# A change to a kernel

A Trainium2 kernel in Tile. Each change is traced through the code before it is run; then its result is given, and at the end why.

## The inputs

From the reference program:

~~~python
kernel_name = 'mk_gnn_resnorm_d1_gnn_r8_99b27d'
_drawn_inputs = setup_inputs
def setup_inputs(seed: int=0):
    np.random.seed(seed)
    _w = jnp.asarray
    def _rec_inputs():
        import jax
        import jax.numpy as jnp
        _gk = jax.random.key(seed)
        x = -0.0003713 + 1 * jax.random.normal(jax.random.fold_in(_gk, 1), (6250, 128), jnp.float32)
        _s = jax.random.randint(jax.random.fold_in(_gk, 2), (100000,), 0, 6250, jnp.int32)
        _d = jax.random.randint(jax.random.fold_in(_gk, 3), (100000,), 0, 6250, jnp.int32)
        _loop = jnp.arange(6250, dtype=jnp.int32)
        src = jnp.concatenate([_s, _d, _loop])
        dst = jnp.concatenate([_d, _s, _loop])
        _o = jnp.argsort(dst, stable=True)
        src = src[_o]
        dst = dst[_o]
        edge_attr_128 = 5.93493e-05 + 1.00006 * jax.random.normal(jax.random.fold_in(_gk, 11), (206250, 128), jnp.float32)
        return (x, src, dst, edge_attr_128)
    x, src, dst, edge_attr_128 = _rec_inputs()
    def _L0_gnn_setup():
        import jax, jax.numpy as jnp
        import numpy as np
        N_NODES = 12500
        N_EDGES = 75000
        HIDDEN = 128
        key = jax.random.key(seed)
        ks = jax.random.split(key, 12)
        s = 0.05
        x = jax.random.normal(ks[0], (N_NODES, HIDDEN), dtype=jnp.float32)
        edge_index = jax.random.randint(ks[1], (2, N_EDGES), 0, N_NODES, dtype=jnp.int64)
        edge_features = jax.random.normal(ks[2], (N_EDGES, HIDDEN), dtype=jnp.float32)
        global_feat = jax.random.normal(ks[3], (1, HIDDEN), dtype=jnp.float32)
        W_c = jax.random.normal(ks[4], (3 * HIDDEN, HIDDEN), dtype=jnp.float32) * s
        b_c = jnp.zeros((HIDDEN,), dtype=jnp.float32)
        W1 = jax.random.normal(ks[5], (HIDDEN, HIDDEN), dtype=jnp.float32) * s
        b1 = jnp.zeros((HIDDEN,), dtype=jnp.float32)
        W2 = jax.random.normal(ks[6], (HIDDEN, HIDDEN), dtype=jnp.float32) * s
        b2 = jnp.zeros((HIDDEN,), dtype=jnp.float32)
        W3 = jax.random.normal(ks[7], (HIDDEN, HIDDEN), dtype=jnp.float32) * s
        b3 = jnp.zeros((HIDDEN,), dtype=jnp.float32)
        return {'x': x, 'edge_index': edge_index, 'edge_features': edge_features, 'global_feat': global_feat, 'W_c': W_c, 'b_c': b_c, 'W1': W1, 'b1': b1, 'W2': W2, 'b2': b2, 'W3': W3, 'b3': b3}
    _L0_gnn_all = _L0_gnn_setup()
    _L0_gnn_in = {k: v for k, v in _L0_gnn_all.items() if k in ('global_feat', 'W_c', 'b_c', 'W1', 'b1', 'W2', 'b2', 'W3', 'b3')}
    del _L0_gnn_all
    return {'x': x, 'src': src, 'dst': dst, 'edge_attr_128': edge_attr_128, 'L0_gnn_global_feat': _L0_gnn_in['global_feat'], 'L0_gnn_W_c': _L0_gnn_in['W_c'], 'L0_gnn_b_c': _L0_gnn_in['b_c'], 'L0_gnn_W1': _L0_gnn_in['W1'], 'L0_gnn_b1': _L0_gnn_in['b1'], 'L0_gnn_W2': _L0_gnn_in['W2'], 'L0_gnn_b2': _L0_gnn_in['b2'], 'L0_gnn_W3': _L0_gnn_in['W3'], 'L0_gnn_b3': _L0_gnn_in['b3']}
def setup_inputs(seed=0):
    import zlib
    import numpy as np
    out = dict(_drawn_inputs(seed))
    spreads = {'L0_gnn_b_c': (0.0, 0.8),
     'L0_gnn_b1': (0.0, 0.8),
     'L0_gnn_b2': (0.0, 0.303),
     'L0_gnn_b3': (0.0, 0.1)}
    factors = {}
    for name, (base, spread) in spreads.items():
        noise = np.random.default_rng([zlib.crc32(name.encode()), seed]).standard_normal(out[name].shape)
        drawn = base * np.exp(spread * noise) if base else spread * noise
        out[name] = jnp.asarray(drawn.astype(out[name].dtype))
    for name, factor in factors.items():
        out[name] = (out[name] * factor).astype(out[name].dtype)
    return out
~~~

## The kernel

This version passes the check below.

~~~python
from contextlib import ExitStack
import concourse.bass as bass
import concourse.tile as tile
from concourse import mybir
from concourse._compat import with_exitstack
F32 = mybir.dt.float32
BF16 = mybir.dt.bfloat16
I32 = mybir.dt.int32
U8 = mybir.dt.uint8
AF = mybir.ActivationFunctionType
ALU = mybir.AluOpType
DVE = mybir.EngineType.DVE
PSUM = bass.MemoryType.PSUM
P = 128
BL = 2 * P
LOAD_COLS = 10
EPS = 1e-5
GROUPS = ((40, 1), (120, 2), (200, 4), (240, 4), (240, 4), (240, 4), (212, 4), (140, 2), (88, 2),
          (44, 1))
CHUNK_ROWS = 1024
PLACES = 3
DIRECT = 48
SET = 12
WIDE = 512
QUAD = 2
FILL = 4
POS_COLS = 20
PART_COLS = 60
AHEAD = (0.75, 0.95, 0.9, 0.75)
LEAD = 3
TABLES = 6
NO_SYNC = mybir.DependencyInfo(mybir.DependencyClass.NoSync, mybir.DependencyReason.SCHED_ONLY)
@with_exitstack
def kernel_body(
    ctx: ExitStack,
    tc: tile.TileContext,
    x: bass.AP,
    src: bass.AP,
    edge_attr: bass.AP,
    global_feat: bass.AP,
    w_c: bass.AP,
    b_c: bass.AP,
    w1: bass.AP,
    b1: bass.AP,
    w2: bass.AP,
    b2: bass.AP,
    w3: bass.AP,
    b3: bass.AP,
    out: bass.AP,
):
    nc = tc.nc
    N, D = x.shape
    E = edge_attr.shape[0]
    assert D == P and E >= P
    NB = N // BL + 1
    T, R = divmod(E, P)
    TC = T + (R > 0)
    W = D + 1
    groups = []
    ND = min(DIRECT, T) // QUAD * QUAD
    c0 = ND
    for size, sub in GROUPS:
        c1 = min(TC, c0 + size)
        if c1 > c0:
            nsc = ((c1 - c0) * P + NB * (sub * P - 1)) // (sub * P)
            groups.append((c0, c1, sub, nsc))
        c0 = c1
    assert c0 == TC
    G = len(groups)
    assert all(nsc * sub * P <= 1 << 16 for _, _, sub, nsc in groups)
    NSC_MAX = max(g[3] for g in groups)
    C_MAX = max(g[1] - g[0] for g in groups)
    const = ctx.enter_context(tc.tile_pool(name="const", bufs=1))
    dram = ctx.enter_context(tc.tile_pool(name="dram", bufs=1, space=bass.MemoryType.DRAM))
    iota_f = const.tile([P, WIDE], F32, name="iota_f")
    nc.gpsimd.iota(iota_f, pattern=[[1, WIDE]], base=0, channel_multiplier=0,
                   allow_small_or_imprecise_dtypes=True)
    part_f = const.tile([P, 1], F32, name="part_f")
    nc.gpsimd.iota(part_f, pattern=[[0, 1]], base=0, channel_multiplier=1,
                   allow_small_or_imprecise_dtypes=True)
    ones = const.tile([P, P], F32, name="ones")
    nc.vector.memset(ones, 1.0)
    ones_h = const.tile([P, P], BF16, name="ones_h")
    nc.vector.memset(ones_h, 1.0)
    upto_h = const.tile([P, P], BF16, name="upto_h")
    nc.vector.tensor_scalar(upto_h, iota_f[:, :P], part_f, -1.0, op0=ALU.is_le, op1=ALU.mult)
    scale_h = const.tile([2, P], BF16, name="scale_h")
    nc.vector.memset(scale_h, 1.0)
    nc.vector.memset(scale_h[:1, :], 256.0)
    pick = const.tile([2, 2], F32, name="pick")
    nc.vector.tensor_scalar(pick, iota_f[:2, :2], part_f[:2], None, op0=ALU.is_equal)
    ident = const.tile([P, P], F32, name="ident")
    nc.vector.tensor_scalar(ident, iota_f[:, :P], part_f, None, op0=ALU.is_equal)
    sums_t = const.tile([P, NB * BL], F32, name="sums_t")
    c_bias = const.tile([P, 1], F32, name="c_bias")
    wc_sb = const.tile([P, 3, D], F32, name="wc_sb")
    w_sb = {n: const.tile([P, D], F32, name=f"{n}_sb") for n in ("w1", "w2", "w3")}
    cols = const.tile([P, 4], F32, name="cols")
    b3_row = const.tile([1, D], F32, name="b3_row")
    z_x = const.tile([P, N], F32, name="z_x")
    fold = const.tile([P, 2, D], F32, name="fold")
    z_bias = const.tile([P, 1], F32, name="z_bias")
    neg_b2 = const.tile([P, 1], F32, name="neg_b2")
    b3_all = const.tile([P, D], F32, name="b3_all")
    rows_of = [nsc * sub * P for _, _, sub, nsc in groups]
    places = [dram.tile([max(rows_of[i::PLACES]), W], F32, name=f"place{i}")
              for i in range(min(G, PLACES))]
    place_of = [g % PLACES for g in range(G)]
    filled_to = [0] * len(places)
    put = {"last": None, "todo": []}
    def put_dma(engine, out, in_):
        ins = engine.dma_start(out, in_).ins
        if put["last"] is not None:
            tc.add_manual_dep(ins, put["last"].name, NO_SYNC, reason="one order of all transfers")
        put["last"] = ins
    def rows_dma(out, in_):
        for _ in range(2):
            if put["todo"]:
                put["todo"].pop(0)()
        put_dma(nc.sync, out, in_)
    def sync_dma(out, in_):
        put_dma(nc.sync, out, in_)
    def node_rows_of(pool, n0, n, bufs=2):
        t = pool.tile([P, 4, D], F32, name="x_sb", bufs=bufs)
        if n // P:
            sync_dma(t[:, :n // P, :],
                             x[n0:n0 + n // P * P, :].rearrange("(b p) d -> p b d", p=P))
        if n % P:
            sync_dma(t[:n % P, n // P, :], x[n0 + n // P * P:n0 + n, :])
        return t
    with ExitStack() as phase:
        keep = phase.enter_context(tc.tile_pool(name="keep", bufs=1))
        per = phase.enter_context(tc.tile_pool(name="per", bufs=2))
        hots_p = phase.enter_context(tc.tile_pool(name="in_block", bufs=4))
        rows_p = phase.enter_context(tc.tile_pool(name="rows", bufs=LEAD + 2))
        chunks_p = phase.enter_context(tc.tile_pool(name="chunks", bufs=4))
        direct_p = phase.enter_context(tc.tile_pool(name="direct", bufs=1))
        hots = phase.enter_context(tc.tile_pool(name="hots", bufs=2))
        ps = phase.enter_context(tc.tile_pool(name="ps", bufs=1, space=PSUM))
        iota_ps = ps.tile([P, BL], F32, name="iota_ps")
        nc.vector.tensor_copy(iota_ps, iota_f[:, :BL])
        src_i = keep.tile([P, TC], I32, name="src_i")
        block = keep.tile([P, TC], BF16, name="block")
        low = keep.tile([P, TC], F32, name="low")
        chunk_i = keep.tile([NB, NSC_MAX], F32, name="chunk_i")
        fill = keep.tile([P, FILL * W], F32, name="fill")
        def whole_nodes(c0, c1):
            n = c1 - c0
            part = src_i[:, c0:c1]
            node = per.tile([P, C_MAX], F32, name="node", bufs=1)[:, :n]
            wrap = per.tile([P, C_MAX], F32, name="wrap", bufs=1)[:, :n]
            nc.vector.tensor_copy(node, part)
            nc.vector.tensor_scalar(wrap, node, 0.0, float(N), op0=ALU.is_lt, op1=ALU.mult)
            nc.vector.tensor_add(node, node, wrap)
            nc.vector.tensor_scalar(node, node, -1.0, float(N), op0=ALU.max, op1=ALU.min)
            nc.vector.tensor_scalar(wrap, node, 0.0, float(N + 1), op0=ALU.is_lt, op1=ALU.mult)
            nc.vector.tensor_add(part, node, wrap)
            return part, node, wrap
        def node_codes(c0, c1):
            n = c1 - c0
            part, node, wrap = whole_nodes(c0, c1)
            part_i = wrap.bitcast(I32)
            nc.vector.tensor_scalar(part_i, part, BL.bit_length() - 1, None, op0=ALU.arith_shift_right)
            nc.vector.tensor_copy(block[:, c0:c1], part_i)
            if R and c1 == TC:
                none = keep.tile([P, 1], F32, name="none")
                nc.vector.tensor_scalar(none, part_f, R - 0.5, 128.0, op0=ALU.is_gt, op1=ALU.mult)
                nc.vector.tensor_add(block[:, T:TC], block[:, T:TC], none)
            low_i = node.bitcast(I32)
            nc.vector.tensor_scalar(low_i, part, BL - 1, None, op0=ALU.bitwise_and)
            nc.vector.tensor_copy(low[:, c0:c1], low_i)
            for g, (a, b, _, _) in enumerate(groups):
                a, b = max(a, c0), min(b, c1)
                if a < b:
                    nc.vector.tensor_scalar(low[:, a:b], low[:, a:b], float(1 + BL * g), None,
                                            op0=ALU.add)
        def fill_rows(g):
            if g >= G:
                return []
            place = place_of[g]
            r0, r1 = filled_to[place], max(filled_to[place], rows_of[g])
            filled_to[place] = r1
            def one(r):
                k = min(FILL, (r1 - r) // P)
                sync_dma(
                    places[place][r:r + P * k, :].rearrange("(p k) c -> p (k c)", p=P),
                    fill[:, :k * W])
            return [lambda r=r: one(r) for r in range(r0, r1, P * FILL)]
        offs_of, pos_of = {}, {}
        def positions(g):
            c0, c1, sub, nsc = groups[g]
            sc = sub * P
            steps = []
            parts = [(a, min(c1, a + PART_COLS)) for a in range(c0, c1, PART_COLS)]
            in_block, so_far, got = {}, {}, {}
            pos = per.tile([P, C_MAX], I32, name="pos")
            pos_of[g] = pos
            def by_col(t):
                return t[:, :NB * POS_COLS].rearrange("p (b g) -> p b g", b=NB)
            def count(k):
                a, b = parts[k]
                n = b - a
                flat = hots_p.tile([P, NB * PART_COLS], BF16, name="ib")[:, :NB * n]
                ib = flat.rearrange("p (b g) -> p b g", b=NB)
                in_block[k] = flat, ib
                nc.vector.tensor_tensor(
                    ib, block[:, a:b].unsqueeze(1).to_broadcast([P, NB, n]),
                    iota_ps[:, :NB].unsqueeze(2).to_broadcast([P, NB, n]), op=ALU.is_equal)
            def count2(k):
                if k == 0:
                    small = ps.tile([P, 4, P], F32, name="small", bufs=2)
                    got["sum"] = by_col(small.rearrange("p a b -> p (a b)"))
                n = parts[k][1] - parts[k][0]
                for j0 in range(0, n, POS_COLS):
                    j1 = min(n, j0 + POS_COLS)
                    nc.tensor.matmul(
                        got["sum"][:, :, :j1 - j0], ones_h, in_block[k][1][:, :, j0:j1],
                        start=(k == 0 and j0 == 0), stop=(k == len(parts) - 1 and j1 == n))
            def totals():
                wide = min(POS_COLS, c1 - c0)
                size_f = per.tile([P, NB], F32, name="size_f")
                size_i = per.tile([P, NB], I32, name="size_i")
                size = per.tile([P, NB], F32, name="size")
                end = per.tile([P, NB], F32, name="end")
                start = per.tile([P, NB], I32, name="start")
                half = per.tile([2, 2, NB], I32, name="half")
                low_f = per.tile([2, NB], F32, name="low_f")
                begin = per.tile([2, NB], BF16, name="begin")
                nc.vector.tensor_reduce(
                    size_f, got.pop("sum")[:, :, :wide],
                    axis=mybir.AxisListType.X, op=ALU.add)
                nc.vector.tensor_scalar(size_i, size_f, float(sc - 1), None, op0=ALU.add)
                nc.vector.tensor_scalar(size_i, size_i, sc.bit_length() - 1, None,
                                        op0=ALU.arith_shift_right)
                nc.vector.tensor_copy(size, size_i)
                nc.vector.tensor_tensor_scan(end, ones[:, :NB], size, 0.0,
                                             op0=ALU.mult, op1=ALU.add)
                nc.vector.tensor_sub(size, end, size)
                nc.vector.tensor_scalar(start, size, float(sc), None, op0=ALU.mult)
                nc.vector.tensor_scalar(half[:, 0], start[:2], 8, None, op0=ALU.arith_shift_right)
                nc.vector.tensor_scalar(half[:, 1], start[:2], 255, None, op0=ALU.bitwise_and)
                nc.vector.tensor_scalar(low_f, half[:, 1], pick[:, 1:2], None, op0=ALU.mult)
                nc.vector.scalar_tensor_tensor(begin, half[:, 0], pick[:, 0:1], low_f,
                                               op0=ALU.mult, op1=ALU.add)
                got["end"], got["begin"] = end, begin
            def scan(k):
                n = parts[k][1] - parts[k][0]
                t = per.tile([P, NB * PART_COLS], BF16, name="so_far")[:, :NB * n]
                so_far[k] = t.rearrange("p (b g) -> p b g", b=NB)
                last = per.tile([P, NB + 1], BF16, name="last")
                more = per.tile([P, NB], BF16, name="more")
                with nc.allow_low_precision("whole numbers up to 256"):
                    nc.vector.tensor_tensor_scan(
                        t, iota_ps[:, 1:2].to_broadcast([P, NB * n]), in_block[k][0], 0.0,
                        op0=ALU.mult, op1=ALU.add)
                    nc.vector.memset(last[:, :1], 0.0)
                    nc.vector.tensor_copy(last[:, 1:], so_far[k][:, :, n - 1])
                    if k:
                        nc.vector.tensor_sub(more, got["past"], last[:, :NB])
                    else:
                        nc.vector.tensor_scalar(more, last[:, :NB], -1.0, None, op0=ALU.mult)
                    got["more", k] = more
                    if k + 1 < len(parts):
                        got["past"] = per.tile([P, NB], BF16, name="past")
                        nc.vector.tensor_add(got["past"], more, last[:, 1:])
            def place(k, j0, j1):
                m = j1 - j0
                pr = by_col(ps.tile([P, 512], F32, name="pr", bufs=2))[:, :, :m]
                nc.tensor.matmul(pr, upto_h, in_block[k][1][:, :, j0:j1], start=True, stop=False)
                nc.tensor.matmul(pr, ones_h, so_far[k][:, :, j0:j1], start=False, stop=False)
                nc.tensor.matmul(
                    pr, ones_h, got["more", k].unsqueeze(2).to_broadcast([P, NB, m]),
                    start=False, stop=False)
                nc.tensor.matmul(pr, scale_h,
                                 got["begin"].unsqueeze(2).to_broadcast([2, NB, m]),
                                 start=False, stop=True)
                got[k, j0] = pr
            def place2(k, j0, j1):
                a = parts[k][0]
                m = j1 - j0
                at = by_col(per.tile([P, 512], F32, name="at", bufs=1))[:, :, :m]
                nc.vector.tensor_mul(at, got.pop((k, j0)), in_block[k][1][:, :, j0:j1])
                with nc.allow_low_precision("whole numbers below 2^24"):
                    nc.vector.tensor_reduce(
                        pos[:, a - c0 + j0:a - c0 + j1], at.rearrange("p b g -> p g b"),
                        axis=mybir.AxisListType.X, op=ALU.add)
            def chunk_map():
                small = ps.tile([P, 4, P], F32, name="small", bufs=2)
                end_t = per.tile([NB, 1], F32, name="end_t")
                nc.tensor.transpose(small[:NB, 0, :], got["end"], ident)
                nc.vector.tensor_copy(end_t, small[:NB, 0, :1])
                ended = per.tile([NB, NSC_MAX], F32, name="ended")
                nc.vector.tensor_scalar(ended[:, :nsc], chunk_i[:, :nsc], end_t, None,
                                        op0=ALU.is_ge)
                offs = per.tile([1, NSC_MAX], I32, name="offs", bufs=3)
                offs_of[g] = offs
                flat = ps.tile([P, 4, P], F32, name="small", bufs=2).rearrange("p a b -> p (a b)")
                nc.tensor.matmul(flat[:1, :nsc], ones[:NB, :1], ended[:, :nsc],
                                 start=True, stop=True)
                nc.vector.tensor_scalar(offs[:, :nsc], flat[:1, :nsc], float(NB - 1), float(BL),
                                        op0=ALU.min, op1=ALU.mult)
            for k in range(len(parts)):
                steps.append(lambda k=k: count(k))
                if k:
                    steps.append(lambda k=k: count2(k - 1))
            steps.append(lambda: count2(len(parts) - 1))
            steps.append(totals)
            todo = []
            steps.append(lambda: scan(0))
            for k, (a, b) in enumerate(parts):
                for j0 in range(0, b - a, POS_COLS):
                    j1 = min(b - a, j0 + POS_COLS)
                    if j1 == b - a and k + 1 < len(parts):
                        steps.append(lambda k=k: scan(k + 1))
                    steps.append(lambda k=k, j0=j0, j1=j1: place(k, j0, j1))
                    todo.append(lambda k=k, j0=j0, j1=j1: place2(k, j0, j1))
                    if len(todo) > 1:
                        steps.append(todo.pop(0))
            steps += todo
            steps.append(chunk_map)
            return steps
        def reduce_steps(g):
            c0, c1, sub, nsc = groups[g]
            per_load = min(8, CHUNK_ROWS // (sub * P))
            src_rows = places[place_of[g]]
            loads = [(s, min(per_load, nsc - s)) for s in range(0, nsc, per_load)]
            chunks, hot_of = {}, {}
            def load(i):
                s, k = loads[i]
                t = chunks_p.tile([P, CHUNK_ROWS // P, W], F32, name="chunks")
                chunks[i] = t
                sync_dma(
                    t[:, :k * sub].rearrange("p (s j) c -> p s (j c)", j=sub),
                    src_rows[s * sub * P:(s + k) * sub * P, :].rearrange(
                        "(s p j) c -> p s (j c)", p=P, j=sub))
            def match(i):
                s, k = loads[i]
                m = k * sub
                hot = hots.tile([P, CHUNK_ROWS // P, BL], F32, name="hot")
                hot_of[i] = hot
                nc.vector.scalar_tensor_tensor(
                    hot[:, :m], chunks[i][:, :m, D:W].to_broadcast([P, m, BL]),
                    float(1 + BL * g), iota_ps.unsqueeze(1).to_broadcast([P, m, BL]),
                    op0=ALU.subtract, op1=ALU.is_equal)
            def total(i):
                s0, k = loads[i]
                _, at = nc.values_load_multi_w_load_instructions(
                    offs_of[g][:, s0:s0 + k], engines=[DVE], min_val=0, max_val=(NB - 1) * BL,
                    skip_runtime_bounds_check_because="it is held under the last block")
                t, hot = chunks.pop(i), hot_of.pop(i)
                for q in range(0, k, 2):
                    part = ps.tile([P, 2, BL], F32, name="part", bufs=2)
                    for s in range(q, min(k, q + 2)):
                        for j in range(sub):
                            nc.tensor.matmul(part[:, s - q, :], t[:, s * sub + j, :D],
                                             hot[:, s * sub + j],
                                             start=(j == 0), stop=(j == sub - 1))
                    for s in range(q, min(k, q + 2)):
                        here = sums_t[:, bass.ds(at[s], BL)]
                        nc.vector.tensor_add(here, here, part[:, s - q, :])
            steps = []
            n = len(loads)
            for i in range(min(2, n)):
                steps.append(lambda i=i: load(i))
            for i in range(n + 1):
                def one(i=i):
                    if i + 2 < n:
                        load(i + 2)
                    if i < n:
                        match(i)
                    if i:
                        total(i - 1)
                steps.append(one)
            return steps
        def node_rows():
            steps = []
            def flat():
                return ps.tile([P, 4, P], F32, name="small", bufs=2)
            def combine():
                turn = per.tile([P, 2, D], F32, name="turn", bufs=1)
                small = flat()
                nc.tensor.matmul(small[:, 0, :1], wc_sb[:, 2, :], cols[:, 3:4],
                                 start=True, stop=True)
                nc.vector.tensor_add(c_bias, small[:, 0, :1], cols[:, 0:1])
                small = flat()
                for k in range(2):
                    nc.tensor.transpose(small[:, k, :], wc_sb[:, k, :], ident)
                nc.vector.tensor_copy(turn, small[:, :2, :])
                small = flat()
                for k in range(2):
                    nc.tensor.matmul(small[:, k, :], turn[:, k, :], w_sb["w1"],
                                     start=True, stop=True)
                nc.vector.tensor_copy(fold, small[:, :2, :])
            def biases():
                small = flat()
                nc.tensor.matmul(small[:, 0, :1], w_sb["w1"], c_bias, start=True, stop=True)
                nc.vector.tensor_add(z_bias, small[:, 0, :1], cols[:, 1:2])
                nc.vector.tensor_scalar(neg_b2, cols[:, 2:3], -1.0, None, op0=ALU.mult)
                b2_all = per.tile([P, P], F32, name="b2_all", bufs=1)
                nc.vector.tensor_scalar(b2_all, ones, cols[:, 2:3], None, op0=ALU.mult)
                small = flat()
                nc.tensor.matmul(small[:, 0, :], ones[:1, :], b3_row, start=True, stop=False)
                nc.tensor.matmul(small[:, 0, :], b2_all, w_sb["w3"], start=False, stop=True)
                nc.vector.tensor_copy(b3_all, small[:, 0, :])
            x_ts = {}
            def turn(b0):
                n0, n1 = b0 * P, min(N, (b0 + 4) * P)
                x_sb = node_rows_of(per, n0, n1 - n0)
                turned = flat()
                for b in range(b0, -(-n1 // P)):
                    r = min(P, N - b * P)
                    nc.tensor.transpose(turned[:, b - b0, :r], x_sb[:r, b - b0, :], ident[:r, :r])
                x_ts[b0] = per.tile([P, 4 * P], F32, name="x_t")
                nc.vector.tensor_copy(x_ts[b0][:, :n1 - n0],
                                      turned.rearrange("p b n -> p (b n)")[:, :n1 - n0])
            def first(b0):
                n0, n1 = b0 * P, min(N, (b0 + 4) * P)
                z_ps = flat().rearrange("p b n -> p (b n)")
                nc.tensor.matmul(z_ps[:, :n1 - n0], fold[:, 0, :], x_ts.pop(b0)[:, :n1 - n0],
                                 start=True, stop=True)
                nc.vector.tensor_scalar(z_x[:, n0:n1], z_ps[:, :n1 - n0], z_bias, None,
                                        op0=ALU.add)
            steps += [combine, biases]
            for b0 in range(0, -(-N // P), 4):
                steps.append(lambda b0=b0: turn(b0))
                steps.append(lambda b0=b0: first(b0))
            return steps
        def direct_steps():
            steps = []
            if not ND:
                return steps
            NW = -(-NB * BL // WIDE)
            less = keep.tile([P, NW, ND], F32, name="less")
            rows_in, hot_of, sum_of = {}, {}, {}
            def begin():
                first = keep.tile([P, NW], F32, name="first")
                nc.gpsimd.iota(first, pattern=[[WIDE, NW]], base=0, channel_multiplier=0,
                               allow_small_or_imprecise_dtypes=True)
                part, node, _ = whole_nodes(0, ND)
                nc.vector.tensor_copy(node, part)
                nc.vector.tensor_tensor(
                    less, node.unsqueeze(1).to_broadcast([P, NW, ND]),
                    first.unsqueeze(2).to_broadcast([P, NW, ND]), op=ALU.subtract)
            def load(c):
                n = min(SET, ND - c)
                rows_in[c] = direct_p.tile([P, SET, D], F32, name="direct_rows", bufs=2)
                sync_dma(rows_in[c][:, :n],
                         edge_attr[:P * T, :].rearrange("(p t) d -> p t d", p=P)[:, c:c + n, :])
            def compare(c, w, q):
                n = min(WIDE, NB * BL - w * WIDE)
                hot = direct_p.tile([P, QUAD, WIDE], F32, name="direct_hot", bufs=3)
                hot_of[c, w, q] = hot
                for j in range(QUAD):
                    nc.scalar.activation(hot[:, j, :n], iota_f[:, :n], AF.Abs,
                                         bias=less[:, w, c + q + j:c + q + j + 1], scale=-1.0)
                nc.scalar.activation(hot[:, :, :n], hot[:, :, :n], AF.Relu, bias=ones[:, :1],
                                     scale=-1.0)
            def add(c, w, q):
                n = min(WIDE, NB * BL - w * WIDE)
                k = min(SET, ND - c)
                hot = hot_of.pop((c, w, q))
                if q == 0:
                    sum_of[c, w] = ps.tile([P, WIDE], F32, name="direct_sum", bufs=1)
                for j in range(QUAD):
                    nc.tensor.matmul(sum_of[c, w][:, :n], rows_in[c][:, q + j, :], hot[:, j, :n],
                                     start=(q + j == 0), stop=(q + j == k - 1))
                if q + QUAD == k:
                    here = sums_t[:, w * WIDE:w * WIDE + n]
                    nc.vector.tensor_add(here, here, sum_of.pop((c, w))[:, :n])
            jobs = [(c, w, q) for c in range(0, ND, SET) for w in range(NW)
                    for q in range(0, min(SET, ND - c), QUAD)]
            steps += [begin, lambda: load(0)]
            for i in range(len(jobs) + 2):
                def one(i=i):
                    if i < len(jobs):
                        c, w, q = jobs[i]
                        if (w, q) == (NW // 2, 0) and c + SET < ND:
                            load(c + SET)
                        compare(*jobs[i])
                    if i > 1:
                        add(*jobs[i - 2])
                steps.append(one)
            return steps
        pieces = []
        for g, (a, b, _, _) in enumerate(groups):
            for c in range(a, min(b, T), LOAD_COLS):
                pieces.append((g, c, min(LOAD_COLS, min(b, T) - c), P))
            if R and b == TC:
                pieces.append((g, T, 1, R))
        rows_at = {}
        def load_rows(i):
            if i >= len(pieces):
                return
            g, c, k, r = pieces[i]
            rows = rows_p.tile([P, LOAD_COLS, W], F32, name="rows")
            rows_at[i] = rows
            if r == P:
                rows_dma(
                    rows[:, :k, :D],
                    edge_attr[:P * T, :].rearrange("(p t) d -> p t d", p=P)[:, c:c + k, :])
            else:
                rows_dma(rows[:r, 0, :D], edge_attr[P * T:, :])
        def code_rows(i):
            if i >= len(pieces):
                return
            g, c, k, r = pieces[i]
            nc.scalar.copy(rows_at[i][:r, :k, D:W], low[:r, c:c + k].unsqueeze(2))
        def scatter_rows(i):
            g, c, k, r = pieces[i]
            rows = rows_at.pop(i)
            dst = places[place_of[g]][:rows_of[g], :]
            for j in range(k):
                at = pos_of[g][:r, c - groups[g][0] + j:c - groups[g][0] + j + 1]
                s = nc.gpsimd.indirect_dma_start(
                    out=dst, out_offset=bass.IndirectOffsetOnAxis(ap=at, axis=0),
                    in_=rows[:r, j, :], in_offset=None)
                tc.declare_no_dep(s.ins, group="scatter",
                                  reason="no two edges of a group have one position")
                tc.add_to_no_dep_group("scatter", s.ins)
        ET = mybir.EngineType
        with tc.manual_schedule(engines={ET.PE, ET.DVE, ET.Activation, ET.SP}):
            nc.scalar.add_instruction(mybir.InstLoadActFuncSet(
                name=nc.get_next_instruction_name(), act_func_set_id=TABLES))
            if R:
                nc.vector.memset(src_i[:, T:TC], 0)
            nc.vector.memset(fill, -1.0)
            c1 = groups[0][1]
            by_part = src[:P * T].rearrange("(p t) -> p t", p=P)
            put_dma(nc.scalar, src_i[:, ND:c1], by_part[:, ND:c1])
            put["todo"] = fill_rows(0)
            sync_dma(src_i[:, c1:T], by_part[:, c1:])
            if ND:
                sync_dma(src_i[:, :ND], by_part[:, :ND])
            if R:
                sync_dma(src_i[:R, T:TC], src[P * T:].rearrange("(p o) -> p o", o=1))
            nc.gpsimd.iota(chunk_i, pattern=[[1, NSC_MAX]], base=0, channel_multiplier=0,
                           allow_small_or_imprecise_dtypes=True)
            nc.gpsimd.memset(sums_t, 0.0)
            for i in range(LEAD):
                load_rows(i)
            while put["todo"]:
                put["todo"].pop(0)()
            node_codes(ND, c1)
            for i in range(LEAD - 1):
                code_rows(i)
            for step in positions(0):
                step()
            sync_dma(wc_sb, w_c.rearrange("(k p) d -> p k d", p=P))
            for name, w in (("w1", w1), ("w2", w2), ("w3", w3)):
                sync_dma(w_sb[name], w)
            for i, v in enumerate((b_c, b1, b2, global_feat.rearrange("o d -> (o d)"))):
                sync_dma(cols[:, i:i + 1], v.rearrange("(p o) -> p o", o=1))
            sync_dma(b3_row, b3.rearrange("(o d) -> o d", o=1))
            direct = direct_steps()
            left = [0.0] * G
            for g in range(1, G - 3):
                left[g] = max(0.0, groups[g][1] - groups[g][0]
                              - groups[g - 1][3] * groups[g - 1][2] / 3 - (26 if g == 3 else 0))
            direct_at = 0.0
            i = 0
            for g in range(G):
                mine = [q for q in range(len(pieces)) if pieces[q][0] == g]
                prep = []
                if g + 1 < G:
                    prep = [lambda g=g: node_codes(*groups[g + 1][:2])] + positions(g + 1)
                sums = reduce_steps(g - 1) if g else []
                other = node_rows() if g == min(3, G - 1) else []
                filled = fill_rows(g + 1)
                done = [0, 0, 0, 0]
                for q in mine:
                    load_rows(i + LEAD)
                    code_rows(i + LEAD - 1)
                    scatter_rows(i)
                    i += 1
                    now = []
                    for w, todo in enumerate((prep, sums, other, filled)):
                        share = min(1.0, (q - mine[0] + 1) / (AHEAD[w] * len(mine)))
                        upto = int(round(len(todo) * share))
                        now.append(todo[done[w]:upto])
                        done[w] = upto
                    if left[g]:
                        k = int(direct_at + 0.5)
                        direct_at += len(direct) * left[g] / sum(left) / len(mine)
                        now.append(direct[k:int(direct_at + 0.5)])
                    for _, _, step in sorted(
                            (((k + 0.5) / len(part), w, step) for w, part in enumerate(now)
                             for k, step in enumerate(part)), key=lambda t: t[:2]):
                        step()
            for step in reduce_steps(G - 1):
                step()
    work = ctx.enter_context(tc.tile_pool(name="work", bufs=1))
    ps = ctx.enter_context(tc.tile_pool(name="ps_mlp", bufs=1, space=PSUM))
    tiles = [(n0, min(4 * P, N - n0)) for n0 in range(0, N, 4 * P)]
    order = tiles[-1:] + tiles[:-1]
    parts = [order[:4]] + [order[i:i + 3] for i in range(4, len(order) - 3, 3)]
    parts += [order[len(parts) * 3 + 1:-1], order[-1:]]
    h1, h2, sub_z, x_of = {}, {}, {}, {}
    def blocks(w):
        return [(lo, hi, r) for lo, hi, r in ((0, w // P, P), (w // P, -(-w // P), w % P))
                if lo < hi]
    def z_of(layer, n0, w):
        z = ps.tile([P, 4 * P], F32, name="z_ps", bufs=6)
        if layer == 1:
            nc.tensor.matmul(z[:, :w], ident, z_x[:, n0:n0 + w], start=True, stop=False)
            nc.tensor.matmul(z[:, :w], fold[:, 1, :], sums_t[:, n0:n0 + w],
                             start=False, stop=True)
        else:
            nc.tensor.matmul(z[:, :w], w_sb["w2"], h1.pop(n0)[:, :w], start=True, stop=True)
        sub_z[layer, n0] = [z]
    def decay(layer, n0, w):
        away = work.tile([P, 4 * P], F32, name="away", bufs=6)
        bias = cols[:, 2:3] if layer == 2 else 0.0
        nc.scalar.activation(away[:, :w], sub_z[layer, n0][0][:, :w], AF.Abs, bias=bias)
        nc.scalar.activation(away[:, :w], away[:, :w], AF.Exp, scale=-1.0)
        sub_z[layer, n0].append(away)
    def log1p(layer, n0, w):
        away = sub_z[layer, n0][1]
        nc.scalar.activation(away[:, :w], away[:, :w], AF.Ln, bias=ones[:, :1])
    def softplus(layer, n0, w):
        z, away = sub_z.pop((layer, n0))
        h = work.tile([P, 4 * P], F32, name=f"h{layer}", bufs=4)
        least = neg_b2 if layer == 2 else 0.0
        nc.vector.scalar_tensor_tensor(h[:, :w], z[:, :w], least, away[:, :w],
                                       op0=ALU.max, op1=ALU.add)
        (h1 if layer == 1 else h2)[n0] = h
    def open_part(part):
        mv = work.tile([P, 16, nc.vector.BN_AGGR_DIM], F32, name="mv", bufs=2)
        stats = work.tile([P, 16, nc.vector.BN_STATS_DIM], F32, name="stats", bufs=2)
        return {"mv": mv, "stats": stats, "at": 0, "done": []}
    def last_layer(now, n0, w):
        mv, stats, at = now["mv"], now["stats"], now["at"]
        y_ps = ps.tile([P, 4, D], F32, name="y_ps", bufs=2)
        h = h2.pop(n0)
        for q0 in range(0, w, P):
            r = min(P, w - q0)
            nc.tensor.matmul(y_ps[:r, q0 // P, :], h[:, q0:q0 + r], w_sb["w3"],
                             start=True, stop=True)
        y = work.tile([P, 4, D], F32, name="y", bufs=8)
        for lo, hi, r in blocks(w):
            nc.vector.tensor_add(y[:r, lo:hi, :], y_ps[:r, lo:hi, :],
                                 x_of[n0][:r, lo:hi, :])
            for q in range(lo, hi):
                nc.vector.bn_stats(stats[:r, at + q, :], y[:r, q, :])
            if r < P:
                nc.vector.memset(mv[r // 32 * 32:, at + lo:at + hi, :], 1.0)
            for q in range(lo, hi):
                nc.vector.bn_aggr(mv[:r, at + q, :], stats[:r, at + q, :])
        now["done"].append((n0, w, y, at))
        now["at"] += -(-w // P)
    def norm(now, last):
        mv, nb = now["mv"], now["at"]
        rs = work.tile([P, 3, 16], F32, name="rs", bufs=2)
        v, g, t = (rs[:, k, :nb] for k in range(3))
        nc.vector.tensor_scalar(v, mv[:, :nb, 1], EPS, None, op0=ALU.add)
        nc.vector.tensor_scalar(t.bitcast(I32), v.bitcast(I32), 1, None,
                                op0=ALU.arith_shift_right)
        nc.vector.tensor_scalar(g.bitcast(I32), t.bitcast(I32), -1.0, float(0x5F3759DF),
                                op0=ALU.mult, op1=ALU.add)
        for _ in range(3):
            nc.vector.tensor_mul(t, g, g)
            nc.vector.scalar_tensor_tensor(t, t, -0.5, v, op0=ALU.mult, op1=ALU.mult)
            nc.vector.scalar_tensor_tensor(g, t, 1.5, g, op0=ALU.add, op1=ALU.mult)
        engine = nc.vector if last else nc.gpsimd
        for n0, w, y, at in now["done"]:
            for lo, hi, r in blocks(w):
                for q in range(lo, hi):
                    engine.tensor_scalar(y[:r, q, :], y[:r, q, :], mv[:r, at + q, 0:1],
                                         rs[:r, 1, at + q:at + q + 1],
                                         op0=ALU.subtract, op1=ALU.mult)
                m0 = n0 + lo * P
                sync_dma(
                    out[m0:m0 + (hi - lo) * r, :].rearrange("(b p) d -> p b d", p=r),
                    y[:r, lo:hi, :])
    for n0, w in order:
        x_of[n0] = node_rows_of(work, n0, w, bufs=len(tiles))
        for lo, hi, r in blocks(w):
            nc.gpsimd.tensor_tensor(
                x_of[n0][:r, lo:hi, :], x_of[n0][:r, lo:hi, :],
                b3_all[:r].unsqueeze(1).to_broadcast([r, hi - lo, D]), op=ALU.add)
    with tc.manual_schedule(engines={ET.PE, ET.DVE, ET.Activation, ET.SP}):
        part_of = {t: k for k, part in enumerate(parts) for t in part}
        now = None
        z_of(1, *order[0])
        for step in range(len(order) + 2):
            first, second, third = (order[k] if 0 <= k < len(order) else None
                                    for k in (step, step - 1, step - 2))
            if step + 1 < len(order):
                z_of(1, *order[step + 1])
            if second:
                z_of(2, *second)
            for layer, tile_ in ((1, first), (2, second)):
                if tile_:
                    decay(layer, *tile_)
                    log1p(layer, *tile_)
                    softplus(layer, *tile_)
            if third:
                k = part_of[third]
                if third == parts[k][0]:
                    now = open_part(parts[k])
                last_layer(now, *third)
                if third == parts[k][-1]:
                    norm(now, k == len(parts) - 1)
_PRE = "L0_gnn_"
_INS = ["x", "src", "edge_attr_128"] + [
    _PRE + n for n in ("global_feat", "W_c", "b_c", "W1", "b1", "W2", "b2", "W3", "b3")]
def kernel(**inputs):
    import numpy as np
    import concourse.bacc as bacc
    from concourse.bass_utils import run_bass_kernel_spmd
    nc = bacc.Bacc("TRN2", target_bir_lowering=False, num_devices=1)
    arrays, args = {}, []
    for name in _INS:
        a = np.ascontiguousarray(inputs[name])
        arrays[f"in_{name}"] = a
        args.append(nc.dram_tensor(f"in_{name}", a.shape, mybir.dt.from_np(a.dtype),
                                   kind="ExternalInput").ap())
    args.append(nc.dram_tensor("out_0", inputs["x"].shape, F32, kind="ExternalOutput").ap())
    with tile.TileContext(nc) as tc:
        kernel_body(tc, *args)
    r = run_bass_kernel_spmd(nc, [arrays], core_ids=[0])
    return r.results[0]["out_0"]
~~~

## The check

Each version is built for the chip and then run in the instruction-level simulator with its race detector on. The run must end, and the outputs must be finite and agree with the reference within bounds. A version can fail by a data race, a semaphore race, a deadlock, NaN or inf, wrong values, a read of memory that it has not written, or a refusal by the build. The simulator fills memory that was never written with NaN and refuses most reads of bytes that still belong to an earlier tile. Tile gives a tile its slot at its first write; tiles of one tag take their slots in the order in which the code first writes them, while other ready work may be reordered; a deadlock over slots is found when the kernel is built.

## Change 1, to the kernel above

~~~diff
--- before.py
+++ after.py
@@ -26,7 +26,8 @@
 FILL = 4
 POS_COLS = 20
 PART_COLS = 60
-AHEAD = (0.75, 0.95, 0.9, 0.75)
+AHEAD = (0.75, 0.95, None, 0.75)
+SUMS = 3
 LEAD = 3
 TABLES = 6
 NO_SYNC = mybir.DependencyInfo(mybir.DependencyClass.NoSync, mybir.DependencyReason.SCHED_ONLY)
@@ -133,15 +134,15 @@
         per = phase.enter_context(tc.tile_pool(name="per", bufs=2))
         hots_p = phase.enter_context(tc.tile_pool(name="in_block", bufs=4))
         rows_p = phase.enter_context(tc.tile_pool(name="rows", bufs=LEAD + 2))
-        chunks_p = phase.enter_context(tc.tile_pool(name="chunks", bufs=4))
+        chunks_p = phase.enter_context(tc.tile_pool(name="chunks", bufs=5))
         direct_p = phase.enter_context(tc.tile_pool(name="direct", bufs=1))
-        hots = phase.enter_context(tc.tile_pool(name="hots", bufs=2))
+        hots = phase.enter_context(tc.tile_pool(name="hots", bufs=3))
         ps = phase.enter_context(tc.tile_pool(name="ps", bufs=1, space=PSUM))
         iota_ps = ps.tile([P, BL], F32, name="iota_ps")
         nc.vector.tensor_copy(iota_ps, iota_f[:, :BL])
         src_i = keep.tile([P, TC], I32, name="src_i")
         block = keep.tile([P, TC], BF16, name="block")
-        low = keep.tile([P, TC], F32, name="low")
+        low = src_i.bitcast(F32)
         chunk_i = keep.tile([NB, NSC_MAX], F32, name="chunk_i")
         fill = keep.tile([P, FILL * W], F32, name="fill")
         def whole_nodes(c0, c1):
@@ -265,7 +266,8 @@
                         nc.vector.tensor_add(got["past"], more, last[:, 1:])
             def place(k, j0, j1):
                 m = j1 - j0
-                pr = by_col(ps.tile([P, 512], F32, name="pr", bufs=2))[:, :, :m]
+                pr = by_col(ps.tile([P, 4, P], F32, name="small", bufs=2)
+                            .rearrange("p a b -> p (a b)"))[:, :, :m]
                 nc.tensor.matmul(pr, upto_h, in_block[k][1][:, :, j0:j1], start=True, stop=False)
                 nc.tensor.matmul(pr, ones_h, so_far[k][:, :, j0:j1], start=False, stop=False)
                 nc.tensor.matmul(
@@ -342,35 +344,51 @@
                     hot[:, :m], chunks[i][:, :m, D:W].to_broadcast([P, m, BL]),
                     float(1 + BL * g), iota_ps.unsqueeze(1).to_broadcast([P, m, BL]),
                     op0=ALU.subtract, op1=ALU.is_equal)
-            def total(i):
+            at_of = {}
+            pending = []
+            def product(i, q):
+                k = loads[i][1]
+                t, hot = chunks[i], hot_of[i]
+                part = ps.tile([P, 2, BL], F32, name="part", bufs=SUMS)
+                for s in range(q, min(k, q + 2)):
+                    for j in range(sub):
+                        nc.tensor.matmul(part[:, s - q, :], t[:, s * sub + j, :D],
+                                         hot[:, s * sub + j],
+                                         start=(j == 0), stop=(j == sub - 1))
+                if q + 2 >= k:
+                    del chunks[i], hot_of[i]
+                pending.append((i, q, part))
+            def add():
+                i, q, part = pending.pop(0)
                 s0, k = loads[i]
-                _, at = nc.values_load_multi_w_load_instructions(
-                    offs_of[g][:, s0:s0 + k], engines=[DVE], min_val=0, max_val=(NB - 1) * BL,
-                    skip_runtime_bounds_check_because="it is held under the last block")
-                t, hot = chunks.pop(i), hot_of.pop(i)
-                for q in range(0, k, 2):
-                    part = ps.tile([P, 2, BL], F32, name="part", bufs=2)
-                    for s in range(q, min(k, q + 2)):
-                        for j in range(sub):
-                            nc.tensor.matmul(part[:, s - q, :], t[:, s * sub + j, :D],
-                                             hot[:, s * sub + j],
-                                             start=(j == 0), stop=(j == sub - 1))
-                    for s in range(q, min(k, q + 2)):
-                        here = sums_t[:, bass.ds(at[s], BL)]
-                        nc.vector.tensor_add(here, here, part[:, s - q, :])
+                if q == 0:
+                    _, at_of[i] = nc.values_load_multi_w_load_instructions(
+                        offs_of[g][:, s0:s0 + k], engines=[DVE], min_val=0,
+                        max_val=(NB - 1) * BL,
+                        skip_runtime_bounds_check_because="it is held under the last block")
+                for s in range(q, min(k, q + 2)):
+                    here = sums_t[:, bass.ds(at_of[i][s], BL)]
+                    nc.vector.tensor_add(here, here, part[:, s - q, :])
+                if q + 2 >= k:
+                    del at_of[i]
             steps = []
             n = len(loads)
-            for i in range(min(2, n)):
+            for i in range(min(3, n)):
                 steps.append(lambda i=i: load(i))
-            for i in range(n + 1):
+            for i in range(n):
                 def one(i=i):
-                    if i + 2 < n:
-                        load(i + 2)
-                    if i < n:
-                        match(i)
-                    if i:
-                        total(i - 1)
+                    if i + 3 < n:
+                        load(i + 3)
+                    match(i)
+                    for q in range(0, loads[i][1], 2):
+                        product(i, q)
+                        while len(pending) > SUMS - 1:
+                            add()
                 steps.append(one)
+            def end():
+                while pending:
+                    add()
+            steps.append(end)
             return steps
         def node_rows():
             steps = []
@@ -448,7 +466,7 @@
                          edge_attr[:P * T, :].rearrange("(p t) d -> p t d", p=P)[:, c:c + n, :])
             def compare(c, w, q):
                 n = min(WIDE, NB * BL - w * WIDE)
-                hot = direct_p.tile([P, QUAD, WIDE], F32, name="direct_hot", bufs=3)
+                hot = direct_p.tile([P, QUAD, WIDE], F32, name="direct_hot", bufs=4)
                 hot_of[c, w, q] = hot
                 for j in range(QUAD):
                     nc.scalar.activation(hot[:, j, :n], iota_f[:, :n], AF.Abs,
@@ -460,7 +478,7 @@
                 k = min(SET, ND - c)
                 hot = hot_of.pop((c, w, q))
                 if q == 0:
-                    sum_of[c, w] = ps.tile([P, WIDE], F32, name="direct_sum", bufs=1)
+                    sum_of[c, w] = ps.tile([P, WIDE], F32, name="direct_sum", bufs=2)
                 for j in range(QUAD):
                     nc.tensor.matmul(sum_of[c, w][:, :n], rows_in[c][:, q + j, :], hot[:, j, :n],
                                      start=(q + j == 0), stop=(q + j == k - 1))
@@ -555,16 +573,22 @@
             left = [0.0] * G
             for g in range(1, G - 3):
                 left[g] = max(0.0, groups[g][1] - groups[g][0]
-                              - groups[g - 1][3] * groups[g - 1][2] / 3 - (26 if g == 3 else 0))
+                              - groups[g - 1][3] * groups[g - 1][2] / 3 - (9 if 3 <= g < 6 else 0))
             direct_at = 0.0
             i = 0
+            assert G > 6
+            nodes = []
             for g in range(G):
                 mine = [q for q in range(len(pieces)) if pieces[q][0] == g]
                 prep = []
                 if g + 1 < G:
                     prep = [lambda g=g: node_codes(*groups[g + 1][:2])] + positions(g + 1)
                 sums = reduce_steps(g - 1) if g else []
-                other = node_rows() if g == min(3, G - 1) else []
+                if g == 3:
+                    nodes = node_rows()
+                other = nodes[:-(-len(nodes) // (6 - g))] if 3 <= g < 6 else []
+                if 3 <= g < 6:
+                    nodes = nodes[len(other):]
                 filled = fill_rows(g + 1)
                 done = [0, 0, 0, 0]
                 for q in mine:
@@ -574,7 +598,12 @@
                     i += 1
                     now = []
                     for w, todo in enumerate((prep, sums, other, filled)):
-                        share = min(1.0, (q - mine[0] + 1) / (AHEAD[w] * len(mine)))
+                        share = (q - mine[0] + 1) / len(mine)
+                        if w == 2:
+                            share = (share - 0.8) / 0.15
+                        else:
+                            share = share / AHEAD[w]
+                        share = max(0.0, min(1.0, share))
                         upto = int(round(len(todo) * share))
                         now.append(todo[done[w]:upto])
                         done[w] = upto
~~~

### Trace

1. The diff, hunk by hunk.
 - Constants: `AHEAD[2]` becomes `None`; `SUMS = 3` is new.
 - Pools: `chunks` 4 to 5 buffers, `hots` 2 to 3.
 - `low` becomes `src_i.bitcast(F32)`, an alias in place of its own tile.
 - `place`: `pr` moves from its own PSUM tag to tag `small` (2 buffers).
 - `reduce_steps`: `total` splits into `product` (PE) and `add` (DVE), with a queue `pending`, `part` at 3 buffers, loads 3 ahead, and a last step `end`.
 - `direct_hot` 3 to 4 buffers, `direct_sum` 1 to 2.
 - Main loop: `left` subtracts 9 for g = 3, 4, 5; node steps are split over those three groups and placed late in each.

2. Sizes. N = 6250, so NB = 25; E = 206250, so T = 1611, R = 42, TC = 1612; ND = 48. The groups begin at 48, 88, 208, 408, 648, 888, 1128, 1340, 1480, 1568 and end at 1612, so G = 10 and `assert G > 6` holds. The nsc values are 64, 84, 74, 84, 84, 84, 77, 94, 68, 68; NSC_MAX = 94 and C_MAX = 240.

3. PSUM banks. `iota_ps` 1, `small` 2, `part` 3 (each [2,256] fp32, 2048 bytes), `direct_sum` 2, `pr` gone: 8 in all. That is exactly the eight banks the Trainium skill gives under PSUM. `pr` uses 500 of the 512 columns, inside one bank.

4. SBUF bytes per partition, each slot padded to 32.
 - const: 59776 (`sums_t` 25600, `z_x` 25024, the rest 9152).
 - keep: `src_i` 6464, `block` 3232, `chunk_i` 384, `fill` 2080, `less` 2496, `first` 64, `none` 32: 14752.
 - per: node and wrap 1920, pos 1920, the `totals` tiles 2112, `so_far` 6016, last/more/past 384, `at` 2048, end_t/ended/offs 1984, turn and b2_all 1536, x_sb and x_t 8192: 26112.
 - in_block 12032; rows 5 × 5184 = 25920; chunks 5 × 4128 = 20640; direct 12288 + 16384 = 28672; hots 3 × 8192 = 24576.
 Sum: 212480. The skill's SBUF page puts the usable part at about 208 KiB, 212992. It fits with a few hundred bytes left. Keeping the separate `low` would have exceeded it. The margin is thin, and the figure is approximate, so some risk stays. The later `work` pool opens after these pools, `const` apart, close.

5. Does the alias `low` destroy node numbers still needed? In `node_codes(c0, c1)`, `whole_nodes` writes `part` (src_i), the shift reads it for `block`, the `bitwise_and` reads it into `low_i`, which lies in `node`, and only then does `nc.vector.tensor_copy(low[:, c0:c1], low_i)` overwrite it. No later line reads these columns as integers. Column ranges of the calls are disjoint: 48..88, 88..208, up to 1568..1612. `direct_steps` reads columns 0..47, which `node_codes` never touches. For the last column, the DMA of 42 rows and the memset precede it. `code_rows` reads fp32 written through the same view. Nothing stale is read.

6. Is the view itself usable before a write? The code already makes views of unwritten tiles (`ps.tile(...).rearrange(...)`), and int/float bitcasts of one tile are written and read in `node_codes` and `norm`. Both types are 4 bytes, so widths and alignment hold. Dependencies belong to the underlying tile; even the DMA that filled a column reaches the overwrite through the DVE reads before it.

7. Does `pr` under tag `small` deadlock under the manual order? PE's first write of a new `small` needs a free slot, and it is sure to get one if every read that frees one comes earlier in code. In `positions`, `sum` is live from `count2(0)` to `totals`, before any `place`. Then place(0), place(1), place2(0), place(2), place2(1): at most two live, the older read before the third allocation. `steps += todo` drains both before `chunk_map`, which takes two in turn, the first already read by `tensor_copy(end_t, ...)`.

8. Can node steps, which also take `small`, land between two live `pr`? In g = 3 there are 24 pieces. `prep` reaches share 1 at piece 18 (18/24 = 0.75). `other` uses (share − 0.8)/0.15, clamped: piece 19 gives 0.79, hence none; piece 20 is the first. g = 4 and 5 also have 24 pieces. So `prep` is finished before any `turn` or `first`, and each node step reads its `small` inside the step. The late start is what closes this.

9. Are all node steps run? `node_rows` has 2 + 2·13 = 28. g = 3 takes 10, g = 4 takes 9 of 18, g = 5 takes 9 of 9. At the last piece the share is clamped to 1. The g = 4 slice ends on a `turn`, whose `x_t` waits for `first` in g = 5; nothing else takes that tag in between. `z_x` is complete long before the last phase. `AHEAD[2]` = None is never divided by, because w == 2 takes the other branch.

10. `part` slots. First trip, sub = 1, k = 8: products q = 0, 2, 4 leave pending 3, so add(q = 0) follows at once. Then product q = 6 takes the freed third slot, and add(q = 2) follows. Middle trip, sub = 4, k = 2: one product per load, two left pending. Last: `end` drains both. At most 3 live against 3 buffers, and each freeing add precedes the fourth product. g = 6 with 77 chunks ends on k = 1, whose add touches column 0 only, the one written.

11. Offsets. `at_of[i]` is loaded when its q == 0 is popped and deleted at its last q; FIFO order means one set of at most 8 DVE values is live, as before. Between load and use stand DVE matches that load no values. Reads of `offs_of[g]` end with `end` in the same iteration; `offs` has 3 slots for groups g−1, g and g+1.

12. Chunk slots. Step i loads i+3, then matches and multiplies i. Chunks i to i+3 are live: 4 of 5. `load(i + 3)` needs the slot of i−2, whose matmuls are already issued. `hot` is used within its step; 3 slots suffice. With n loads, `if i + 3 < n` and the first three starts cover all. `del chunks[i], hot_of[i]` comes on the final q only.

13. Matmul flags: the group in column half 0 of `part` finishes before half 1 starts, so the bank-wide clear of bits described by the skill harms no open sum. The same holds for `pr`, one group per bank.

14. Direct path: jobs i−2..i are live, 3 of 4; `direct_sum` is read at its last q before reuse matters. `left` for g = 1..6 is about 99, 144, 132, 119, 119, 100, all positive, and the rounded share ends at `len(direct)`, so no step is dropped.

15. Forecast: no fault found. The riskiest new access is the overwrite of `src_i` through `low`, closed by the `bitwise_and` into `low_i` that precedes it. Remaining doubt is the thin SBUF margin, which would show as a build refusal. The version is expected to pass.

Verdict before the run: it passes the check (chance of passing: 86 in 100).

### Result

The version passed the check. It also gave the right result on a Trainium2 chip.

## Why change 1 passed

A near version deadlocked:

~~~text
DeadlockException: Deadlock detected!
Tile direct_hot_4352 (needed by I-4353, InstActivation from kernel.py::472) is waiting for a slot of tag 'direct_hot' (without tag= or offset=, a tile's tag is its name) of pool 'direct' (bufs=4); all of that tag's slots are held by direct_hot_4132, direct_hot_4208, direct_hot_4244, direct_hot_4307.
Tile small_4240 (needed by I-4241, InstMatmult from kernel.py::437) is waiting for a slot of tag 'small' (without tag= or offset=, a tile's tag is its name) of pool 'ps' (bufs=2); all of that tag's slots are held by small_4173, small_4215.
[cut]
~~~

From that version to this one:

~~~diff
--- before.py
+++ after.py
@@ -27,5 +27,5 @@
 POS_COLS = 20
 PART_COLS = 60
-AHEAD = (0.75, 0.95, 0.9, 0.75)
+AHEAD = (0.75, 0.95, None, 0.75)
 SUMS = 3
 LEAD = 3
@@ -574,7 +574,9 @@
             for g in range(1, G - 3):
                 left[g] = max(0.0, groups[g][1] - groups[g][0]
-                              - groups[g - 1][3] * groups[g - 1][2] / 3 - (26 if g == 3 else 0))
+                              - groups[g - 1][3] * groups[g - 1][2] / 3 - (9 if 3 <= g < 6 else 0))
             direct_at = 0.0
             i = 0
+            assert G > 6
+            nodes = []
             for g in range(G):
                 mine = [q for q in range(len(pieces)) if pieces[q][0] == g]
@@ -583,5 +585,9 @@
                     prep = [lambda g=g: node_codes(*groups[g + 1][:2])] + positions(g + 1)
                 sums = reduce_steps(g - 1) if g else []
-                other = node_rows() if g == min(3, G - 1) else []
+                if g == 3:
+                    nodes = node_rows()
+                other = nodes[:-(-len(nodes) // (6 - g))] if 3 <= g < 6 else []
+                if 3 <= g < 6:
+                    nodes = nodes[len(other):]
                 filled = fill_rows(g + 1)
                 done = [0, 0, 0, 0]
@@ -593,5 +599,10 @@
                     now = []
                     for w, todo in enumerate((prep, sums, other, filled)):
-                        share = min(1.0, (q - mine[0] + 1) / (AHEAD[w] * len(mine)))
+                        share = (q - mine[0] + 1) / len(mine)
+                        if w == 2:
+                            share = (share - 0.8) / 0.15
+                        else:
+                            share = share / AHEAD[w]
+                        share = max(0.0, min(1.0, share))
                         upto = int(round(len(todo) * share))
                         now.append(todo[done[w]:upto])
~~~

The easiest place to break is tag `small`, which now serves `pr` as well as the node steps and has `bufs=2`. `positions` deliberately keeps two `pr` tiles unread: a step is popped only by `if len(todo) > 1`, so `place` of the next columns comes before `place2` of the former ones. A node step put in that gap writes a third `small` on PE, and its DVE read stands ahead of the pending `place2` in the manually fixed order. PE then waits for a slot that only `place2` frees, and DVE waits for PE.

The near version spread `prep` by 0.75 and all of `node_rows()` by 0.9 over the same group 3, so the two overlapped. Its message fits: `small_4240`, needed by an `InstMatmult`, waits while `small_4173` and `small_4215` hold both slots. They are likely two `pr` tiles; the message does not say. The `direct_hot` wait is likely a consequence, since a halted PE no longer issues the matmuls that free those tiles.

Here `share = (share - 0.8) / 0.15`, clamped at 0, starts node steps at piece 20 of 24 in groups 3, 4 and 5, while `prep` ends at piece 18. The split `nodes[:-(-len(nodes) // (6 - g))]` spreads the 28 steps over those groups. The rule, two slots and a fixed order, comes from the code and the message.

The trace in hindsight. The forecast was right. Step 8 decided it: it asked whether a node step can land between two live `pr`, and closed that with the right counts, 18 for the end of `prep` and 20 for the first node step.

Step 7 is false in one place: "`steps += todo` drains both before `chunk_map`". The loop pops whenever `len(todo) > 1`, so one `place2` is left, not two; the conclusion stands.

The result settles the open doubt of steps 4 and 15: the build accepted the space, whose sum recounts to 212480 bytes against about 208 KiB. It also settles the alias of `low` and `src_i` for this order, on the simulator and on the chip.

To carry over. When a PSUM tile is moved into a tag that other steps share under a manual order, count the tiles deliberately left unread and check that the schedule lets no other user of the tag in between.
